# A change to a kernel

A Trainium2 kernel in raw Bass. Each change is traced through the code before it is run; then its result is given, and at the end why.

## The inputs

The reference program's inputs, by name, type and shape:

~~~text
x: float32 [1250, 512]
src: int32 [40000]
dst: int32 [40000]
edge_weight: float32 [40000]
L0_gnn_W_self: float32 [512, 512]
L0_gnn_W_neigh: float32 [512, 512]
L0_gnn_bias: float32 [512]
L0_gnn_gamma: float32 [512]
L0_gnn_beta: float32 [512]
L0_mix_Wq: float32 [512, 512]
L0_mix_bq: float32 [512]
L0_mix_Wk: float32 [512, 512]
L0_mix_bk: float32 [512]
L0_mix_Wv: float32 [512, 512]
L0_mix_bv: float32 [512]
L0_mix_Wo: float32 [512, 512]
L0_mix_bo: float32 [512]
L0_mix_W1: float32 [512, 256]
L0_mix_b1: float32 [256]
L0_mix_W2: float32 [256, 512]
L0_mix_b2: float32 [512]
L0_mix_g1: float32 [512]
L0_mix_be1: float32 [512]
L0_mix_g2: float32 [512]
L0_mix_be2: float32 [512]
L0_ffn_Wg: float32 [512, 16]
L0_ffn_bg: float32 [16]
L0_ffn_We: float32 [16, 512, 512]
L0_ffn_be: float32 [16, 512]
L1_gnn_W_conv: float32 [512, 128]
L1_gnn_b_conv: float32 [128]
L1_gnn_W_lin: float32 [128, 512]
L1_gnn_b_lin: float32 [512]
L1_mix_Wq: float32 [512, 512]
L1_mix_bq: float32 [512]
L1_mix_Wk: float32 [512, 512]
L1_mix_bk: float32 [512]
L1_mix_Wv: float32 [512, 512]
L1_mix_bv: float32 [512]
L1_mix_Wo: float32 [512, 512]
L1_mix_bo: float32 [512]
L1_mix_temperature: float32 [1]
L1_ffn_ln_g: float32 [512]
L1_ffn_ln_b: float32 [512]
L1_ffn_w_r: float32 [8, 512]
L1_ffn_b_r: float32 [8]
L1_ffn_W1: float32 [8, 512, 2048]
L1_ffn_b1: float32 [8, 2048]
L1_ffn_W2: float32 [8, 2048, 512]
L1_ffn_b2: float32 [8, 512]
~~~

## The kernel

This version passes the check below. Parts that the changes do not touch are left out, as marked.

~~~python
from contextlib import ExitStack, contextmanager
import concourse.bass as bass
from concourse import mybir
ALU = mybir.AluOpType
ACT = mybir.ActivationFunctionType
F32 = mybir.dt.float32
F32R = mybir.dt.float32r
I32 = mybir.dt.int32
U32 = mybir.dt.uint32
AX_X = mybir.AxisListType.X
P = 128
D = 512
KD = D // P
NODES = 1250
NT = 125
T = NODES // NT
# ... lines 17 to 31 left out
EXPERTS = 8
# ... lines 33 to 35 left out
SLOT_TILES = (2 * NODES + EXPERTS * (P - 1)) // P
class Steps:
    def __init__(self, engine, semaphore):
        self.engine, self.semaphore = engine, semaphore
        self.before, self.done, self.round, self.per_round = 0, 0, None, 0
# ... lines 41 to 44 left out
    def step(self, instruction):
        instruction.then_inc(self.semaphore, 1)
        self.done += 1
    def settle(self):
        self.engine.wait_ge(self.semaphore, self.count())
    def link(self, instruction):
        self.step(instruction)
        self.settle()
    @contextmanager
    def rounds(self, n, per_round):
        self.before, self.done = self.before + self.done, 0
# ... lines 56 to 59 left out
        self.before, self.done, self.round = self.before + n * per_round, 0, None
def staggered(steps, per_round, first, second, third, n=T, ways=2):
    first(0, 0)
    first(1, 1)
    second(0, 0)
    first(2, 2 % ways)
    second(1, 1)
    third(0, 0)
    rounds = (n - 3) // ways
    with steps.rounds(rounds, per_round) as j:
        for i in range(2, 2 + ways):
            t = j * ways + i
            first(t + 1, (i + 1) % ways)
            second(t, i % ways)
            third(t - 1, (i - 1) % ways)
    for t in range(2 + ways * rounds, n):
        if t + 1 < n:
            first(t + 1, (t + 1) % ways)
        second(t, t % ways)
        third(t - 1, (t - 1) % ways)
    third(n - 1, (n - 1) % ways)
def nothing(t, u):
# ... lines 82 to 84 left out
def tile(a, t):
    return a[0:NT, t, :] if isinstance(t, int) else a[0:NT, bass.ds(t, 1), :].squeeze(1)
# ... lines 87 to 92 left out
class Memory:
# ... lines 94 to 99 left out
    def psum(self, name, shape, dtype=F32):
        return self.stack.enter_context(self.nc.psum_tensor(self.prefix + name, shape, dtype))
# ... lines 102 to 111 left out
class Norm:
# ... lines 113 to 118 left out
    def tile_stats(self, t):
        return self.stats[0:NT, t, :] if isinstance(t, int) else self.stats[0:NT, bass.ds(t, 1), :].squeeze(1)
    def all_stats(self, nc, steps, x):
        with steps.rounds(T // 2, 2) as j:
            for u in range(2):
                t = j * 2 + u
                steps.step(nc.vector.bn_stats(tile(self.stats, t), tile(x, t)))
        steps.settle()
    def variance(self, nc, steps, t=None):
# ... lines 128 to 130 left out
        stats = self.stats[0:NT] if t is None else self.tile_stats(t)
        mean0, mean1, var0, var1 = ((stats[:, :, i] if t is None else stats[:, i:i + 1]) for i in (1, 4, 2, 5))
        steps.step(v.tensor_tensor(mean, mean0, mean1, ALU.add))
        steps.step(v.tensor_tensor(diff, mean0, mean1, ALU.subtract))
        steps.link(v.tensor_tensor(var, var0, var1, ALU.add))
        steps.step(v.tensor_scalar(mean, mean, 0.5, None, ALU.mult))
        steps.step(v.tensor_tensor(diff, diff, diff, ALU.mult))
# ... lines 138 to 152 left out
def edge_positions(nc, A, g):
    with ExitStack() as stack:
# ... lines 155 to 166 left out
        before = m.sb("before", [P, P])
# ... lines 168 to 170 left out
        ps_before, ps_total = m.psum("ps_before", [P, NB]), m.psum("ps_total", [P, NB])
        ps_table = m.psum("ps_table", [P, 2 * NG // 2])
# ... lines 173 to 195 left out
        def _(pool):
            nc.gpsimd.memset(g.ones[:], 1.0).then_inc(made, 1)
            nc.gpsimd.memset(g.ident[:], 0.0).then_inc(made, 1)
# ... lines 199 to 203 left out
            nc.gpsimd.affine_select(out=g.ident[:], in_=g.ident[:], compare_op=ALU.not_equal, fill=1.0, base=0,
# ... lines 205 to 222 left out
        def _(dve):
# ... lines 224 to 227 left out
            c.step(v.memset(ones_e[:], 1.0))
            c.step(v.memset(ones_b[:], 1.0))
            c.step(v.memset(block[:], 0.0))
            c.step(v.memset(rank[:], -1.0))
            c.step(v.tensor_scalar(bucket_i[r, :], dst_i[r, :], 5, None, ALU.logical_shift_right))
# ... lines 233 to 243 left out
            c.step(v.tensor_copy(low[r, :], low_i[r, :]))
# ... lines 245 to 247 left out
            c.step(v.scalar_tensor_tensor(g.records[r, :, 0], block[r, :], -float(NT), src_f, ALU.mult, ALU.add))
            c.step(v.scalar_tensor_tensor(g.records[r, :, 1], block[r, :], float(BUCKET), low[r, :], ALU.mult, ALU.add))
            c.link(v.tensor_copy(high_r[r, :], weight[r, :]))
            c.step(v.tensor_copy(g.records[r, :, 2], high_r[r, :]))
# ... lines 252 to 266 left out
            with c.rounds(NB // 2, 4) as j:
                for u in range(2):
                    c.step(v.tensor_scalar(member[r, u, :], bucket[r, :], bucket_no[r, bass.ds(j * 2 + u, 1)], None,
                                           ALU.is_equal))
                c.settle()
                for u in range(2):
                    c.step(v.tensor_tensor_scan(running[r, u, :], ones_e[r, :], member[r, u, :],
                                                first_rank[r, bass.ds(j * 2 + u, 1)], ALU.mult, ALU.add))
                c.settle()
# ... lines 276 to 281 left out
            c.step(v.tensor_scalar(low_i[r, :], dst_i[r, :], P - 1, None, ALU.bitwise_and))
# ... lines 283 to 288 left out
        def _(pe):
# ... lines 290 to 294 left out
            for h in range(2):
                last = pe.matmul(ps_table[0:1, h * half:(h + 1) * half], group_bucket[0:half, h:h + 1],
                                 g.ident[0:half, 0:half], start=True, stop=True)
            last.then_inc(summed, 1)
class Shared:
    def __init__(self, nc, stack):
        m = Memory(nc, stack)
        self.x, self.xn = m.sb("x_rows", [P, T, D]), m.sb("xn_rows", [P, T, D])
        self.ones, self.ident = m.sb("ones", [P, P]), m.sb("ident", [P, P])
        self.before, self.iota = m.sb("before", [P, P]), m.sb("iota", [P, ONE_HOT])
# ... lines 305 to 320 left out
def flow_attention(nc, A, g):
    with ExitStack() as stack:
# ... lines 323 to 327 left out
        q, k, v_ = (m.sb(n, [P, T, D]) for n in ("q", "k", "v"))
# ... lines 329 to 338 left out
        n1, n2, n3 = Norm(m, "n1"), Norm(m, "n2"), Norm(m, "n3")
        ps_t = m.psum("ps_t", [P, 2, D])
        ps_a, ps_b, ps_c = (m.psum(n, [P, D]) for n in ("ps_a", "ps_b", "ps_c"))
        ps_k, ps_q = m.psum("ps_k", [P, D]), m.psum("ps_q", [P, D])
        ps_e = m.psum("ps_e", [P, HEADS])
        names = ("weights in_ready turned_out turned_ready q_done k_done v_done q_out k_out v_out q_ready k_ready "
                 "sums_done sums_out scaled_ready scaled_used sums2_done sums2_out allocated exponent clipped "
                 "w_ready w_used kv_done kv_out mix_done mix_out x1_ready "
                 "d_in d_turned d_ready d_done d_out f_in f_turned f_ready h_done h_ready f_done f_out chain")
# ... lines 348 to 370 left out
        def _(dve):
# ... lines 372 to 375 left out
            n1.all_stats(nc, c, g.x)
            n1.variance(nc, c)
            with c.rounds(T // 2, 2) as j:
                for u in range(2):
                    t = j * 2 + u
                    c.step(n1.apply(nc, tile(g.xn, t), tile(g.x, t), t))
            c.settle()
            n2.all_stats(nc, c, g.xn)
            n2.variance(nc, c)
            dve.wait_ge(s["weights"], 16 * 16)
            def prepare(t, u):
                dve.wait_ge(s["turned_out"], t + 1)
                c.link(n2.apply(nc, work[r, u, :], tile(g.xn, t), t))
                c.link(v.tensor_tensor(work[r, u, :], work[r, u, :], rows["g1"][r, :], ALU.mult))
                v.tensor_tensor(work[r, u, :], work[r, u, :], rows["be1"][r, :], ALU.add).then_inc(s["in_ready"], 1)
            def add_biases(t, u):
                for name, ps, to in (("q", ps_a, q), ("k", ps_b, k), ("v", ps_c, v_)):
                    dve.wait_ge(s[name + "_done"], t + (3 if name == "v" else 1))
                    v.tensor_tensor(tile(to, t), out(ps), rows["b" + name][r, :], ALU.add).then_inc(s[name + "_out"], 1)
            staggered(c, 4, prepare, add_biases, nothing)
            def softened(ps, to):
                c.step(v.tensor_scalar(to[:], ps[:], FLOW_EPS, None, ALU.add))
            def dots(sink_to, source_to):
                with c.rounds(T // 2, 8) as j:
                    for u in range(2):
                        t = j * 2 + u
                        for buf, a, b_, to in ((work, q, k_sum, sink_to), (work2, k, q_sum, source_to)):
                            c.step(v.scalar_tensor_tensor(buf[r, u, :], tile(a, t), FLOW_EPS, b_[r, :], ALU.add, ALU.mult))
                    c.settle()
                    for u in range(2):
                        t = j * 2 + u
                        for buf, to in ((work, sink_to), (work2, source_to)):
                            c.step(v.reduce_sum(tile(to, t), heads(buf[r, u, :]), AX_X))
                    c.settle()
            dve.wait_ge(s["q_ready"], T)
            dve.wait_ge(s["k_ready"], T)
            dve.wait_ge(s["sums_done"], 1)
            softened(ps_k, k_sum)
            softened(ps_q, q_sum)
            c.settle()
            dots(sink, source)
            c.settle()
            c.step(v.reciprocal(sink[r], sink[r]))
            c.link(v.reciprocal(source[r], source[r]))
            with c.rounds(T // 2, 0) as j:
                for u in range(2):
                    t = j * 2 + u
                    dve.wait_ge(s["scaled_used"], t + 1)
                    v.tensor_tensor(heads(work[r, u, :]), heads(tile(q, t)), over_head(tile(sink, t)),
                                    ALU.mult).then_inc(s["scaled_ready"], 1)
                    v.tensor_tensor(heads(work2[r, u, :]), heads(tile(k, t)), over_head(tile(source, t)),
                                    ALU.mult).then_inc(s["scaled_ready"], 1)
            dve.wait_ge(s["sums2_done"], 1)
            softened(ps_k, k_sum)
            softened(ps_q, q_sum)
            c.settle()
            dots(to_sink, to_source)
            c.settle()
            v.tensor_scalar(to_source[r], to_source[r], -1.0, 1.0, ALU.max, ALU.min).then_inc(s["clipped"], 1)
            dve.wait_ge(s["exponent"], 2)
            c.link(v.tensor_tensor(sink[r], sink[r], to_sink[r], ALU.mult))
            with c.rounds(T // 2, 0) as j:
                for u in range(2):
                    t = j * 2 + u
                    dve.wait_ge(s["w_used"], t + 1)
                    v.tensor_tensor(heads(work[r, u, :]), heads(tile(v_, t)), over_head(tile(share, t)),
                                    ALU.mult).then_inc(s["w_ready"], 1)
            c.step(v.memset(kv_t[:], 0.0))
            dve.wait_ge(s["kv_done"], 1)
            c.link(v.reciprocal(e_sum[r, :], ps_e[r, :]))
            c.link(v.tensor_scalar(e_sum[r, :], e_sum[r, :], float(NODES), None, ALU.mult))
            c.step(v.tensor_tensor(sink[r], sink[r], e_sum[r, :].unsqueeze(1).broadcast_to([NT, T, HEADS]), ALU.mult))
            kv = ps_a[:].rearrange("p (k n) -> p k n", k=KD)
            v.tensor_copy(kv_t[0:DH, :, 0:DH], kv[0:DH, :, 0:DH]).then_inc(s["kv_out"], 1)
            v.tensor_copy(kv_t[DH:P, :, DH:P], kv[DH:P, :, DH:P]).then_inc(s["kv_out"], 1)
            c.settle()
            def scale_q(t, u):
                dve.wait_ge(s["d_turned"], t + 1)
                v.tensor_tensor(heads(work[r, u, :]), heads(tile(q, t)), over_head(tile(sink, t)),
                                ALU.mult).then_inc(s["d_in"], 1)
            def attended(t, u):
# ... lines 457 to 465 stand in the diff
                c.link(n3.apply(nc, work[r, u, :], tile(v_, t), t))
                c.link(v.tensor_tensor(work[r, u, :], work[r, u, :], rows["g2"][r, :], ALU.mult))
                v.tensor_tensor(work[r, u, :], work[r, u, :], rows["be2"][r, :], ALU.add).then_inc(s["f_in"], 1)
            def add_up(t, u):
                c.link(v.tensor_tensor(work2[r, u, :], tile(v_, t), rows["b2"][r, :], ALU.add))
                dve.wait_ge(s["f_done"], t + 3)
                v.tensor_tensor(work2[r, u, :], work2[r, u, :], ps_c[r, :], ALU.add).then_inc(s["f_out"], 1)
                dve.wait_ge(s["f_out"], t + 2)
                c.step(v.tensor_tensor(tile(g.x, t), tile(g.x, t), work2[r, u, :], ALU.add))
            staggered(c, 8, prepare_ff, nothing, add_up)
            c.settle()
        @block.scalar
        def _(act):
            n1.root(nc, act)
            n2.root(nc, act)
            def copy_turned(done, ready, used, t, u):
                act.wait_ge(done, t + 3)
                act.wait_ge(used, t + 1)
                nc.scalar.copy(turned[:, u].rearrange("p k n -> p (k n)"), ps_t[:, u, 0:KD * NT]).then_inc(ready, 1)
            def evacuate(t, u):
                copy_turned(s["turned_out"], s["turned_ready"], s["v_done"], t, u)
            def sigmoids(t, u):
                for name, to in (("q", q), ("k", k)):
                    act.wait_ge(s[name + "_out"], t + 2)
                    nc.scalar.activation(tile(to, t), tile(to, t), ACT.Sigmoid).then_inc(s[name + "_ready"], 1)
            a = Steps(act, s["allocated"])
            staggered(a, 0, evacuate, sigmoids, nothing)
            act.wait_ge(s["clipped"], 1)
            nc.scalar.activation(to_sink[0:NT], to_sink[0:NT], ACT.Sigmoid).then_inc(s["exponent"], 1)
            nc.scalar.activation(share[0:NT], to_source[0:NT], ACT.Exp).then_inc(s["exponent"], 1)
            for i in range(KD):
                act.wait_ge(s["mix_done"], i + 1)
                nc.scalar.copy(mixed_w[:, i, :], (ps_b, ps_c)[i % 2][:]).then_inc(s["mix_out"], 1)
            staggered(a, 0, lambda t, u: copy_turned(s["d_turned"], s["d_ready"], s["d_done"], t, u), nothing, nothing)
            n3.root(nc, act)
            def evacuate_ff(t, u):
                copy_turned(s["f_turned"], s["f_ready"], s["h_done"], t, u)
            def gelu(t, u):
                act.wait_ge(s["h_done"], t + 3)
                act.wait_ge(s["f_done"], t + 1)
                nc.scalar.activation(hidden[:, u, 0, :], ps_a[:, 0:NT], ACT.Gelu, bias=b1[:, 0:1]).then_inc(s["h_ready"], 1)
                nc.scalar.activation(hidden[:, u, 1, :], ps_b[:, 0:NT], ACT.Gelu, bias=b1[:, 1:2]).then_inc(s["h_ready"], 1)
            staggered(a, 0, evacuate_ff, gelu, nothing)
        @block.tensor
        def _(pe):
            for n in ("turned_out", "v_done", "scaled_used", "w_used", "d_turned", "d_done", "f_turned", "h_done", "f_done"):
                pe.sem_inc(s[n], 2)
            pe.sem_inc(s["q_out"], 1)
            pe.sem_inc(s["k_out"], 1)
            pe.sem_inc(s["v_out"], 1)
            pe.sem_inc(s["d_out"], 1)
            pe.sem_inc(s["f_out"], 1)
            pe.sem_inc(s["h_ready"], 2)
            pe.wait_ge(s["weights"], 16 * 16)
            b = Steps(pe, s["allocated"])
            ones = g.ones[0:NT, :]
            def turn(ready, done, source):
                def f(t, u):
                    pe.wait_ge(ready, t + 1)
                    for i in range(KD):
                        last = pe.transpose(ps_t[:, u, i * NT:(i + 1) * NT], source[0:NT, u, i * P:(i + 1) * P],
                                            g.ident[0:NT, 0:NT])
                    last.then_inc(done, 1)
                return f
            def linear(ps, u, weight):
                for i in range(KD):
                    last = pe.matmul(ps[0:NT, :], turned[:, u, i, :], weight[:, i, :], start=(i == 0), stop=(i == KD - 1))
                return last
            def project(t, u):
                pe.wait_ge(s["turned_ready"], t + 1)
                for name, ps in (("q", ps_a), ("k", ps_b), ("v", ps_c)):
                    pe.wait_ge(s[name + "_out"], t + 1)
                    linear(ps, u, w["W" + name]).then_inc(s[name + "_done"], 1)
            def add_sums(t, u):
                pe.wait_ge(s["q_ready"], t + 1)
                pe.matmul(ps_q[:], ones, tile(q, t), start=is_tile(t, 0), stop=is_tile(t, T - 1))
                pe.wait_ge(s["k_ready"], t + 1)
                last = pe.matmul(ps_k[:], ones, tile(k, t), start=is_tile(t, 0), stop=is_tile(t, T - 1))
                if is_tile(t, T - 1):
                    last.then_inc(s["sums_done"], 1)
            staggered(b, 0, turn(s["in_ready"], s["turned_out"], work), project, add_sums)
# ... lines 547 to 554 left out
            staggered(b, 0, nothing, add_scaled, nothing)
# ... lines 556 to 566 left out
            staggered(b, 0, nothing, products, nothing)
# ... lines 568 to 574 left out
            def attend(t, u):
                pe.wait_ge(s["d_ready"], t + 1)
                pe.wait_ge(s["d_out"], t + 1)
                linear(ps_b, u, mixed_w).then_inc(s["d_done"], 1)
            staggered(b, 0, turn(s["d_in"], s["d_turned"], work), attend, nothing)
            pe.wait_ge(s["d_out"], T + 1)
# ... lines 581 to 594 left out
            staggered(b, 0, turn(s["f_in"], s["f_turned"], work), ff_up, ff_down)
def adjacency(nc, g, counts, weights):
# ... lines 597 to 599 left out
    with ExitStack() as stack:
# ... lines 601 to 605 left out
        ps_c, ps_w = m.psum("ps_c", [P, BUFS, 512]), m.psum("ps_w", [P, BUFS, 512])
# ... lines 607 to 621 left out
        def _(pool):
# ... lines 623 to 639 left out
            staggered(Steps(pool, chain), 0, fetch_numbers, build_rows, scale_low, NG, BUFS)
            pool.wait_ge(begun, NG)
        @block.vector
        def _(dve):
# ... lines 644 to 664 left out
            staggered(Steps(dve, chain), 0, build_columns, nothing, add, NG, BUFS)
            dve.wait_ge(added, NG + BUFS)
            for b in range(T):
                own = weights[0:NT, b, b * NT:(b + 1) * NT]
                last = v.tensor_tensor(own, own, g.ident[0:NT, 0:NT], ALU.add)
# ... lines 670 to 672 left out
        def _(act):
# ... lines 674 to 682 left out
            staggered(Steps(act, chain), 0, nothing, scale, nothing, NG, BUFS)
        @block.tensor
        def _(pe):
# ... lines 686 to 700 left out
            staggered(Steps(pe, chain), 0, nothing, product, nothing, NG, BUFS)
def graph_conv_0(nc, A, g, counts, weights):
    with ExitStack() as stack:
# ... lines 704 to 711 left out
        ps_t = m.psum("ps_t", [P, 2, D])
        ps_around = m.psum("ps_around", [P, KD, 256])
        ps_self, ps_neigh = m.psum("ps_self", [P, D]), m.psum("ps_neigh", [P, D])
        ps_degree = m.psum("ps_degree", [P, 2, T])
# ... lines 716 to 726 left out
        def _(pool):
# ... lines 728 to 730 left out
            staggered(Steps(pool, s["used"]), 0, copy, nothing, nothing)
        @block.scalar
        def _(act):
# ... lines 734 to 744 left out
            staggered(Steps(act, s["used"]), 0, evacuate, evacuate_around, root)
# ... lines 746 to 748 left out
        def _(dve):
# ... lines 750 to 758 left out
            def combine(t, u):
# ... lines 760 to 764 left out
                c.link(v.bn_stats(n1.tile_stats(t), tile(h, t)))
# ... lines 766 to 769 left out
                c.step(v.tensor_tensor(tile(g.x, t), tile(g.x, t), tile(h, t), ALU.add))
            staggered(c, 34, nothing, combine, nothing)
# ... lines 772 to 782 left out
            c.settle()
        @block.tensor
        def _(pe):
# ... lines 786 to 796 left out
            def gather_and_turn(t, u):
# ... lines 798 to 806 left out
                for k in range(KD):
                    last = pe.transpose(ps_t[:, u, k * NT:(k + 1) * NT], work[0:NT, u, k * P:(k + 1) * P],
                                        g.ident[0:NT, 0:NT])
# ... lines 810 to 823 left out
            staggered(Steps(pe, s["used"]), 0, gather_and_turn, linears, nothing)
def expert_choice_0(nc, A, g):
    with ExitStack() as stack:
# ... lines 827 to 836 left out
        ps_t, ps_mean = m.psum("ps_t", [P, 2, D]), m.psum("ps_mean", [P, D])
        ps_y, ps_scores = m.psum("ps_y", [P, 2, D]), m.psum("ps_scores", [P, EXPERTS_0])
# ... lines 839 to 852 left out
        def _(pool):
# ... lines 854 to 857 left out
            staggered(Steps(pool, s["used"]), 0, copy, nothing, nothing)
        @block.scalar
        def _(act):
# ... lines 861 to 867 left out
            staggered(Steps(act, s["used"]), 0, evacuate, nothing, nothing)
        @block.vector
        def _(dve):
# ... lines 871 to 873 left out
            n1.all_stats(nc, c, g.x)
# ... lines 875 to 896 left out
            def combine(t, u):
# ... lines 898 to 900 left out
                c.step(v.scalar_tensor_tensor(tile(g.x, t), work_y[r, u, :], top[r, 0:1], tile(g.x, t), ALU.mult, ALU.add))
                c.settle()
            staggered(c, 2, nothing, combine, nothing)
        @block.tensor
        def _(pe):
# ... lines 906 to 912 left out
            staggered(Steps(pe, s["used"]), 0, nothing, add_up, nothing)
            pe.wait_ge(s["logits"], 1)
            pe.matmul(ps_scores[:], spread[:], g.ident[0:EXPERTS_0, 0:EXPERTS_0], start=True, stop=True).then_inc(s["scored"], 1)
            def turn(t, u):
                pe.wait_ge(s["copied"], t + 1)
                for k in range(KD):
                    last = pe.transpose(ps_t[:, u, k * NT:(k + 1) * NT], work[0:NT, u, k * P:(k + 1) * P],
                                        g.ident[0:NT, 0:NT])
# ... lines 921 to 929 left out
            staggered(Steps(pe, s["used"]), 0, turn, linear, nothing)
def layer_1(nc, A, g, weights):
    with ExitStack() as stack:
# ... lines 933 to 941 left out
        qw, kw, both = m.sb("qw", [P, 2, D]), m.sb("kw", [P, 2, D]), m.sb("both", [P, 2, D])
# ... lines 943 to 946 left out
        ps_t = m.psum("ps_t", [P, 2, D])
        ps_q, ps_k, ps_v = (m.psum(n, [P, D]) for n in ("ps_q", "ps_k", "ps_v"))
        ps_conv = m.psum("ps_conv", [P, D])
        ps_around, ps_row = m.psum("ps_around", [P, 2 * NT]), m.psum("ps_row", [P, D])
# ... lines 951 to 969 left out
        def _(dve):
# ... lines 971 to 975 left out
            n1.all_stats(nc, c, g.x)
# ... lines 977 to 980 left out
            def prepare(t, u):
                dve.wait_ge(s["turned_out"], t + 1)
                n1.apply(nc, work[r, u, :], tile(g.x, t), t).then_inc(s["in_ready"], 1)
                c.step(n1.apply(nc, tile(g.xn, t), tile(g.x, t), t))
# ... lines 985 to 990 left out
            def dots(t, u):
                dve.wait_ge(s["q_ready"], t + 1)
                dve.wait_ge(s["k_ready"], t + 1)
                c.step(v.tensor_tensor(both[r, u, :], qw[r, u, :], kw[r, u, :], ALU.mult))
                c.step(v.reduce_sum(tile(q_sum, t), heads(qw[r, u, :]), AX_X))
                c.link(v.reduce_sum(tile(k_sum, t), heads(kw[r, u, :]), AX_X))
                c.link(v.reduce_sum(tile(qk, t), heads(both[r, u, :]), AX_X))
            staggered(c, 10, prepare, add_biases, dots)
            c.settle()
# ... lines 1000 to 1023 left out
            def combine(t, u):
                dve.wait_ge(s["o_done"], t + 3)
                c.step(v.tensor_tensor(both[r, u, :], ps_q[r, :], b_lin[r, :], ALU.add))
# ... lines 1027 to 1031 left out
            staggered(c, 6, attend, nothing, combine)
        @block.scalar
        def _(act):
# ... lines 1035 to 1046 left out
            staggered(a, 0, copy_turned(s["turned_out"], s["turned_ready"], s["conv_done"]), sigmoids, nothing)
# ... lines 1048 to 1056 left out
            staggered(a, 0, turned_o, around_out, nothing)
        @block.tensor
        def _(pe):
            for n in ("turned_out", "conv_done", "o_turned", "o_done"):
                pe.sem_inc(s[n], 2)
            for n in ("q_out", "k_out", "v_out", "conv_out", "o_out"):
                pe.sem_inc(s[n], 1)
            b = Steps(pe, s["used"])
            pe.wait_ge(s["arrived"], 16 * 13)
            pe.wait_ge(s["spread_ready"], 1)
            pe.matmul(ps_row[:], conv_spread[:], w_lin[:], start=True, stop=True).then_inc(s["row_done"], 1)
            def turn(ready, done):
                def f(t, u):
                    pe.wait_ge(ready, t + 1)
                    for k in range(KD):
                        last = pe.transpose(ps_t[:, u, k * NT:(k + 1) * NT], work[0:NT, u, k * P:(k + 1) * P],
                                            g.ident[0:NT, 0:NT])
                    last.then_inc(done, 1)
                return f
            def project(t, u):
                pe.wait_ge(s["turned_ready"], t + 1)
                for name, ps, matrix in (("q", ps_q, w["Wq"]), ("k", ps_k, w["Wk"]), ("v", ps_v, w["Wv"]),
                                         ("conv", ps_conv, w_conv)):
                    pe.wait_ge(s[name + "_out"], t + 1)
                    for k in range(KD):
                        last = pe.matmul(ps[0:NT, 0:GCN] if name == "conv" else ps[0:NT, :], turned[:, u, k, :],
                                         matrix[:, k, :], start=(k == 0), stop=(k == KD - 1))
                    last.then_inc(s[name + "_done"], 1)
            staggered(b, 0, turn(s["in_ready"], s["turned_out"]), project, nothing)
            pe.wait_ge(s["conv_out"], T + 1)
            turn_o = turn(s["o_in"], s["o_turned"])
            def gather_and_turn(t, u):
                if u == 0:
                    for k in range(T):
                        into = weights[0:NT, k, t * NT:(t + 2) * NT] if isinstance(t, int) \
                            else weights[0:NT, k, bass.ds(t * NT, 2 * NT)]
                        last = pe.matmul(ps_around[:], conv[0:NT, k, :], into, start=(k == 0), stop=(k == T - 1))
                    last.then_inc(s["around_done"], 2)
                turn_o(t, u)
            def outputs(t, u):
                pe.wait_ge(s["o_ready"], t + 1)
                pe.wait_ge(s["o_out"], t + 1)
                if u == 0:
                    pe.wait_ge(s["around_ready"], t + 2)
                for k in range(KD):
                    pe.matmul(ps_q[0:NT, :], turned[:, u, k, :], w["Wo"][:, k, :], start=(k == 0), stop=(k == KD - 1))
                pe.matmul(ps_k[0:NT, :], around[:, u * NT:(u + 1) * NT], w_lin[:], start=True,
                          stop=True).then_inc(s["o_done"], 1)
            staggered(b, 0, gather_and_turn, outputs, nothing)
FT = DFF // P
FC = DFF // D
HALF = KD * DFF
class Experts:
    def __init__(self, nc, A, stack):
        m = Memory(nc, stack, "ex_")
        self.up, self.down = A["L1_ffn_W1"], A["L1_ffn_W2"]
        self.weights = m.sb("weights", [P, 2 * 2 * HALF])
        self.b1 = m.sb("b1", [P, EXPERTS * FT])
        self.ends = m.sb("ends", [P, EXPERTS], I32)
        self.expert_of, self.buffer_of = m.sb("expert_of", [P, SLOT_TILES], I32), m.sb("buffer_of", [P, SLOT_TILES], I32)
        self.loaded = {(u, part): m.sem(f"loaded{u}_{part}") for u in range(2) for part in ("up", "down")}
    def load(self, sp, e, u):
        up, down = (w[e] if isinstance(e, int) else w[bass.ds(e, 1)].squeeze(0) for w in (self.up, self.down))
        at = 2 * u * HALF
        sp.dma_start(self.weights[:, at:at + HALF].rearrange("p (k f) -> p k f", k=KD),
                     up.rearrange("(k p) f -> p k f", p=P)).then_inc(self.loaded[u, "up"], 16)
        sp.dma_start(self.weights[:, at + HALF:at + 2 * HALF].rearrange("p (f d) -> p f d", f=FT),
                     down.rearrange("(f p) d -> p f d", p=P)).then_inc(self.loaded[u, "down"], 16)
def routing(nc, A, g, x):
    with ExitStack() as stack:
        m = Memory(nc, stack, "ro_")
        router, router_b = m.sb("router", [P, KD, EXPERTS]), m.sb("router_b", [P, EXPERTS])
        ln_g, ln_b = m.sb("ln_g", [P, D]), m.sb("ln_b", [P, D])
        b1_rows, b2 = m.sb("b1_rows", [P, P]), m.sb("b2", [EXPERTS, D])
        work, turned = m.sb("work", [P, 2, D]), m.sb("turned", [P, 2, KD, NT])
        logits, equal, place, chosen, slot, gate_row, *pick = (m.sb(n, [P, T, EXPERTS]) for n in (
            "logits", "equal", "place", "chosen", "slot", "gate_row", "pick0", "pick1"))
        top = [m.sb("top0", [P, T]), m.sb("top1", [P, T])]
        least, odds = m.sb("least", [P, T]), m.sb("odds", [P, T])
        in_tiles, ends, first_slot = (m.sb(n, [P, EXPERTS]) for n in ("in_tiles", "ends", "first_slot"))
        in_tiles_i = m.sb("in_tiles_i", [P, EXPERTS], I32)
        before_tile = m.sb("before_tile", [P, T + 1, EXPERTS])
        past = m.sb("past", [P, SLOT_TILES, EXPERTS])
        tile_expert = m.sb("tile_expert", [P, SLOT_TILES])
        gates_t = m.sb("gates_t", [EXPERTS, 2, NT])
# ... lines 1142 to 1148 stand in the diff
        block = stack.enter_context(nc.Block())
        @block.sync
        def _(sp):
            load_matrix(sp, router, A["L1_ffn_w_r"], s["arrived"])
            load_row(sp, router_b, A["L1_ffn_b_r"], s["arrived"])
            load_row(sp, ln_g, A["L1_ffn_ln_g"], s["arrived"])
            load_row(sp, ln_b, A["L1_ffn_ln_b"], s["arrived"])
            sp.dma_start(b1_rows[:], A["L1_ffn_b1"].rearrange("e (f p) -> (e f) p", p=P)).then_inc(s["arrived"], 16)
            sp.dma_start(b2[:], A["L1_ffn_b2"]).then_inc(s["arrived"], 16)
            x.load(sp, 0, 0)
            x.load(sp, 1, 1)
            sp.wait_ge(s["arrived"], 16 * 6)
        @block.gpsimd
        def _(pool):
            def copy(t, u):
                pool.wait_ge(s["turned_out"], t + 1)
                pool.wait_ge(s["normed"], t + 1)
                nc.gpsimd.tensor_copy(work[0:NT, u, :], tile(g.xn, t)).then_inc(s["in_ready"], 1)
            staggered(Steps(pool, s["used"]), 0, copy, nothing, nothing)
            pool.wait_ge(s["slots_ready"], 2)
            for n in range(2):
                for t in range(T):
                    nc.gpsimd.indirect_dma_start(
                        g.slot_rows, bass.IndirectOffsetOnAxis(ap=g.slots[0:NT, n, t:t + 1], axis=0),
                        g.xn[0:NT, t, :], None).then_inc(g.rows_scattered, 16)
            pool.wait_ge(g.rows_scattered, 16 * 2 * T)
        @block.vector
        def _(dve):
            v = nc.vector
            c = Steps(dve, s["chain"])
            r = slice(0, NT)
            n1.all_stats(nc, c, g.x)
            n1.variance(nc, c)
            with c.rounds(T // 2, 4) as j:
                for u in range(2):
                    c.step(n1.apply(nc, tile(g.xn, j * 2 + u), tile(g.x, j * 2 + u), j * 2 + u))
                c.settle()
                for u in range(2):
                    t = j * 2 + u
                    c.step(v.tensor_tensor(tile(g.x, t), tile(g.x, t), tile(g.xn, t), ALU.add))
            c.settle()
            n2.all_stats(nc, c, g.xn)
            n2.variance(nc, c)
            dve.wait_ge(s["arrived"], 16 * 6)
            with c.rounds(T // 2, 4) as j:
                for u in range(2):
                    t = j * 2 + u
                    c.link(n2.apply(nc, tile(g.xn, t), tile(g.xn, t), t))
                    c.link(v.tensor_tensor(tile(g.xn, t), tile(g.xn, t), ln_g[r, :], ALU.mult))
                    v.tensor_tensor(tile(g.xn, t), tile(g.xn, t), ln_b[r, :], ALU.add).then_inc(s["normed"], 1)
            c.step(v.memset(before_tile[:, 0, :], 0.0))
            dve.wait_ge(s["logits_done"], T + 2)
            all_ = [NT, T, EXPERTS]
            c.link(v.tensor_tensor(logits[r], ps_logits[r], router_b[r, :].unsqueeze(1).broadcast_to(all_), ALU.add))
            numbers = g.iota[r, 0:EXPERTS].unsqueeze(1).broadcast_to(all_)
            for n in range(2):
                c.link(v.tensor_reduce(top[n][r, :], logits[r], AX_X, ALU.max))
                c.link(v.tensor_tensor(equal[r], logits[r], top[n][r, :].unsqueeze(2).broadcast_to(all_), ALU.is_equal))
                c.link(v.scalar_tensor_tensor(place[r], equal[r], -float(EXPERTS), numbers, ALU.mult, ALU.add))
                c.link(v.tensor_reduce(least[r, :], place[r], AX_X, ALU.min))
                c.link(v.tensor_tensor(pick[n][r], place[r], least[r, :].unsqueeze(2).broadcast_to(all_), ALU.is_equal))
                if n == 0:
                    c.link(v.scalar_tensor_tensor(logits[r], pick[n][r], -3e38, logits[r], ALU.mult, ALU.add))
            v.tensor_tensor(chosen[r], pick[0][r], pick[1][r], ALU.add).then_inc(s["picked"], 1)
            v.tensor_tensor(odds[r, :], top[1][r, :], top[0][r, :], ALU.subtract).then_inc(s["odds_in"], 1)
            dve.wait_ge(s["counted"], 2)
            for t in range(T):
                c.link(v.tensor_tensor(before_tile[:, t + 1, :], before_tile[:, t, :], ps_counts[:, 1, t, :], ALU.add))
            c.link(v.tensor_scalar(in_tiles[:], before_tile[:, T, :], float(P - 1), None, ALU.add))
            c.link(v.tensor_copy(in_tiles_i[:], in_tiles[:]))
            c.link(v.tensor_scalar(in_tiles_i[:], in_tiles_i[:], 7, None, ALU.logical_shift_right))
            c.link(v.tensor_copy(in_tiles[:], in_tiles_i[:]))
            c.link(v.tensor_tensor_scan(ends[:], g.ones[:, 0:EXPERTS], in_tiles[:], 0.0, ALU.mult, ALU.add))
            c.step(v.tensor_copy(x.ends[:], ends[:]))
            c.link(v.tensor_tensor(first_slot[:], ends[:], in_tiles[:], ALU.subtract))
            c.link(v.tensor_scalar(first_slot[:], first_slot[:], float(P), None, ALU.mult))
            c.link(v.tensor_tensor(slot[r], before_tile[r, 0:T, :], first_slot[r, :].unsqueeze(1).broadcast_to(all_), ALU.add))
            c.link(v.tensor_tensor(slot[r], slot[r], ps_counts[r, 0], ALU.add))
            for n in range(2):
                c.link(v.tensor_tensor(place[r], slot[r], pick[n][r], ALU.mult))
                c.link(v.reduce_sum(least[r, :], place[r], AX_X))
                v.tensor_copy(g.slots[r, n, :], least[r, :]).then_inc(s["slots_ready"], 1)
                dve.wait_ge(s["slots_ready"], n + 1)
            tiles = [P, SLOT_TILES, EXPERTS]
            c.link(v.tensor_tensor(past[:], ends[:].unsqueeze(1).broadcast_to(tiles),
                                   g.iota[:, 0:SLOT_TILES].unsqueeze(2).broadcast_to(tiles), ALU.is_le))
            c.link(v.reduce_sum(tile_expert[:], past[:], AX_X))
            c.link(v.tensor_scalar(tile_expert[:], tile_expert[:], float(EXPERTS - 1), None, ALU.min))
            c.link(v.tensor_copy(x.expert_of[:], tile_expert[:]))
            c.link(v.tensor_scalar(x.buffer_of[:], x.expert_of[:], 1, None, ALU.bitwise_and))
            dve.wait_ge(s["odds_ready"], 1)
            c.link(v.tensor_scalar(g.gates[r, 0, :], odds[r, :], 1.0, None, ALU.add))
            c.link(v.reciprocal(g.gates[r, 0, :], g.gates[r, 0, :]))
            c.link(v.tensor_tensor(g.gates[r, 1, :], odds[r, :], g.gates[r, 0, :], ALU.mult))
# ... lines 1243 to 1251 stand in the diff
        @block.scalar
        def _(act):
            n1.root(nc, act)
            n2.root(nc, act)
            act.wait_ge(s["b1_turned"], 1)
            nc.scalar.copy(x.b1[:], ps_b1[:]).then_inc(s["b1_ready"], 1)
            def evacuate(t, u):
                act.wait_ge(s["turned_out"], t + 3)
                act.wait_ge(s["logits_done"], t + 1)
                nc.scalar.copy(turned[:, u].rearrange("p k n -> p (k n)"), ps_t[:, u, 0:KD * NT]).then_inc(s["turned_ready"], 1)
            staggered(Steps(act, s["used"]), 0, evacuate, nothing, nothing)
            act.wait_ge(s["odds_in"], 1)
            nc.scalar.activation(odds[0:NT, :], odds[0:NT, :], ACT.Exp).then_inc(s["odds_ready"], 1)
            act.wait_ge(s["b1_ready"], 1)
        @block.tensor
        def _(pe):
            for n in ("turned_out", "logits_done"):
                pe.sem_inc(s[n], 2)
            pe.wait_ge(s["arrived"], 16 * 6)
            pe.transpose(ps_b1[:], b1_rows[:], g.ident[:]).then_inc(s["b1_turned"], 1)
            def turn(t, u):
                pe.wait_ge(s["in_ready"], t + 1)
                for k in range(KD):
                    last = pe.transpose(ps_t[:, u, k * NT:(k + 1) * NT], work[0:NT, u, k * P:(k + 1) * P],
                                        g.ident[0:NT, 0:NT])
                last.then_inc(s["turned_out"], 1)
            def score(t, u):
                pe.wait_ge(s["turned_ready"], t + 1)
                for k in range(KD):
                    last = pe.matmul(tile(ps_logits, t), turned[:, u, k, :], router[:, k, :], start=(k == 0), stop=(k == KD - 1))
                last.then_inc(s["logits_done"], 1)
            staggered(Steps(pe, s["used"]), 0, turn, score, nothing)
            pe.wait_ge(s["picked"], 1)
            picked = chosen[0:NT].rearrange("p t e -> p (t e)")
            pe.matmul(ps_counts[0:NT, 0].rearrange("p t e -> p (t e)"), g.before[0:NT, 0:NT], picked, start=True,
                      stop=True).then_inc(s["counted"], 1)
# ... lines 1288 to 1296 stand in the diff
                pe.matmul(ps_bias[0:NT, :], gates_t[:, t % 2, :], b2[:], start=True, stop=True).then_inc(s["bias_done"], 1)
def expert_tiles(nc, g, x):
    with ExitStack() as stack:
        m = Memory(nc, stack, "et_")
        turned, hidden_t = m.sb("turned", [P, KD, P]), m.sb("hidden_t", [P, FT, P])
        rows_in, y = g.xn[:, 0, :], g.xn[:, 1, :]
        ps_t, ps_y = m.psum("ps_t", [P, D]), m.psum("ps_y", [P, D])
        ps_h = m.psum("ps_h", [P, 2, KD, P])
        names = ("weights_ready rows_loaded rows_turned rows_ready up_done hidden_ready tiles_done y_out y_stored finished")
        s = {n: m.sem(n) for n in names.split()}
        block = stack.enter_context(nc.Block())
        out_rows = g.slot_out.rearrange("(n p) d -> n p d", p=P)
        in_rows = g.slot_rows.rearrange("(n p) d -> n p d", p=P)
        def entry(engine, table, t, most):
            return engine.value_load(table[0:1, bass.ds(t, 1)], min_val=0, max_val=most)
        def last_end(engine):
            return engine.value_load(x.ends[0:1, EXPERTS - 1:EXPERTS], min_val=0, max_val=SLOT_TILES)
        @contextmanager
        def used_tiles(engine):
            total = last_end(engine)
            with engine.Fori(0, SLOT_TILES) as t:
                with engine.If(t < total):
                    yield t
        @block.sync
        def _(sp):
            with sp.Fori(0, EXPERTS // 2 - 1) as j:
                for u in range(2):
                    last_tile = sp.value_load(x.ends[0:1, bass.ds(j * 2 + u, 1)], min_val=0, max_val=SLOT_TILES)
                    sp.wait_ge(s["tiles_done"], last_tile + 1)
                    x.load(sp, j * 2 + (u + 2), u)
        @block.gpsimd
        def _(pool):
            for e in range(EXPERTS):
                for part in ("up", "down"):
                    pool.wait_ge(x.loaded[e % 2, part], 16 * (e // 2 + 1))
                    pool.sem_inc(s["weights_ready"], 1)
            pool.wait_ge(s["weights_ready"], 2 * EXPERTS)
        @block.vector
        def _(dve):
            def move_turned(t):
                dve.wait_ge(s["rows_turned"], t + 1)
                nc.vector.tensor_copy(turned[:].rearrange("p k n -> p (k n)"), ps_t[:]).then_inc(s["rows_ready"], 1)
            move_turned(0)
            with used_tiles(dve) as t:
                move_turned(t + 1)
                dve.wait_ge(s["tiles_done"], t + 2)
                dve.wait_ge(s["y_stored"], t * 16 + 16)
                nc.vector.tensor_copy(y, ps_y[:]).then_inc(s["y_out"], 1)
        @block.scalar
        def _(act):
            def load_rows(t):
                act.dma_start(rows_in, in_rows[t] if isinstance(t, int) else in_rows[bass.ds(t, 1)].squeeze(0)
                              ).then_inc(s["rows_loaded"], 16)
            load_rows(0)
            act.wait_ge(s["rows_turned"], 1)
            load_rows(1)
            with used_tiles(act) as t:
                e = entry(act, x.expert_of, t, EXPERTS - 1)
                act.wait_ge(s["tiles_done"], t + 1)
                for f in range(FC):
                    act.wait_ge(s["up_done"], t * FC + (f + 1))
                    for i in range(KD):
                        last = nc.scalar.activation(hidden_t[:, f * KD + i, :], ps_h[:, f % 2, i, :],
                                                    ACT.Gelu, bias=x.b1[:, bass.ds(e * FT + (f * KD + i), 1)])
                    last.then_inc(s["hidden_ready"], 1)
                act.wait_ge(s["rows_turned"], t + 2)
                load_rows(t + 2)
                act.wait_ge(s["y_out"], t + 2)
                act.dma_start(out_rows[bass.ds(t, 1)].squeeze(0), y).then_inc(s["y_stored"], 16)
            act.wait_ge(s["y_stored"], last_end(act) * 16 + 16)
            act.sem_inc(s["finished"], 1)
            act.wait_ge(s["rows_loaded"], last_end(act) * 16 + 32)
            act.sem_inc(s["finished"], 1)
            act.wait_ge(s["finished"], 2)
        @block.tensor
        def _(pe):
            pe.sem_inc(s["hidden_ready"], 2)
            pe.sem_inc(s["tiles_done"], 1)
            pe.sem_inc(s["y_out"], 1)
            pe.sem_inc(s["y_stored"], 16)
            def turn_rows(t):
                pe.wait_ge(s["rows_loaded"], t * 16 + 16)
                for k in range(KD):
                    last = pe.transpose(ps_t[:, k * P:(k + 1) * P], rows_in[:, k * P:(k + 1) * P], g.ident[:])
                last.then_inc(s["rows_turned"], 1)
            turn_rows(0)
            with used_tiles(pe) as t:
                e = entry(pe, x.expert_of, t, EXPERTS - 1)
# ... lines 1385 to 1470 left out
~~~

## The check

Each version is built for the chip and then run in the instruction-level simulator with its race detector on. The run must end, and the outputs must be finite and agree with the reference within bounds. A version can fail by a data race, a semaphore race, a deadlock, NaN or inf, wrong values, a read of memory that it has not written, or a refusal by the build. The simulator fills memory that was never written with NaN and refuses most reads of bytes that still belong to an earlier tile.

## Change 1, to the kernel above

~~~diff
--- before.py
+++ after.py
@@ -457,9 +457,10 @@
                 dve.wait_ge(s["d_done"], t + 3)
                 c.link(v.tensor_tensor(work2[r, u, :], out(ps_b), rows["bo"][r, :], ALU.add))
                 v.tensor_tensor(tile(v_, t), work2[r, u, :], tile(g.xn, t), ALU.add).then_inc(s["d_out"], 1)
-            staggered(c, 2, scale_q, attended, nothing)
-            dve.wait_ge(s["d_out"], T + 1)
-            n3.all_stats(nc, c, v_)
+                dve.wait_ge(s["d_out"], t + 2)
+                c.step(v.bn_stats(n3.tile_stats(t), tile(v_, t)))
+            staggered(c, 4, scale_q, attended, nothing)
+            c.settle()
             n3.variance(nc, c)
             def prepare_ff(t, u):
                 dve.wait_ge(s["f_turned"], t + 1)
@@ -1142,7 +1143,7 @@
         n1, n2 = Norm(m, "n1"), Norm(m, "n2")
         ps_t = m.psum("ps_t", [P, 2, D])
         ps_logits, ps_counts, ps_b1 = m.psum("ps_logits", [P, T, EXPERTS]), m.psum("ps_counts", [P, 2, T, EXPERTS]), m.psum("ps_b1", [P, P])
-        ps_gates, ps_bias = m.psum("ps_gates", [P, NT]), m.psum("ps_bias", [P, D])
+        ps_gates, ps_bias = m.psum("ps_gates", [P, 2, NT]), m.psum("ps_bias", [P, D])
         names = ("arrived normed in_ready turned_out turned_ready logits_done b1_turned b1_ready picked counted odds_in "
                  "odds_ready gates_in gates_turned gates_ready bias_done bias_out slots_ready chain used")
         s = {n: m.sem(n) for n in names.split()}
@@ -1243,9 +1244,13 @@
             c.step(v.tensor_tensor(place[r], pick[0][r], g.gates[r, 0, :].unsqueeze(2).broadcast_to(all_), ALU.mult))
             c.link(v.tensor_tensor(equal[r], pick[1][r], g.gates[r, 1, :].unsqueeze(2).broadcast_to(all_), ALU.mult))
             v.tensor_tensor(gate_row[r], place[r], equal[r], ALU.add).then_inc(s["gates_in"], 1)
+            def move_gates(t):
+                dve.wait_ge(s["gates_turned"], t + 1)
+                v.tensor_copy(gates_t[:, t % 2, :], ps_gates[0:EXPERTS, t % 2, :]).then_inc(s["gates_ready"], 1)
+            move_gates(0)
             for t in range(T):
-                dve.wait_ge(s["gates_turned"], t + 1)
-                v.tensor_copy(gates_t[:, t % 2, :], ps_gates[0:EXPERTS, :]).then_inc(s["gates_ready"], 1)
+                if t + 1 < T:
+                    move_gates(t + 1)
                 dve.wait_ge(s["bias_done"], t + 1)
                 v.tensor_tensor(g.x[r, t, :], g.x[r, t, :], ps_bias[r, :], ALU.add).then_inc(s["bias_out"], 1)
             dve.wait_ge(s["bias_out"], T)
@@ -1288,9 +1293,15 @@
             pe.matmul(ps_counts[:, 1].rearrange("p t e -> p (t e)"), g.ones[0:NT, :], picked, start=True,
                       stop=True).then_inc(s["counted"], 1)
             pe.wait_ge(s["gates_in"], 1)
+            def turn_gates(t):
+                pe.matmul(ps_gates[0:EXPERTS, t % 2, :], gate_row[0:NT, t, :], g.ident[0:NT, 0:NT], start=True,
+                          stop=True).then_inc(s["gates_turned"], 1)
+            turn_gates(0)
             for t in range(T):
-                pe.matmul(ps_gates[0:EXPERTS, :], gate_row[0:NT, t, :], g.ident[0:NT, 0:NT], start=True,
-                          stop=True).then_inc(s["gates_turned"], 1)
+                if t:
+                    pe.wait_ge(s["gates_ready"], t)
+                if t + 1 < T:
+                    turn_gates(t + 1)
                 pe.wait_ge(s["gates_ready"], t + 1)
                 if t:
                     pe.wait_ge(s["bias_out"], t)
~~~

### Trace

1. The hunks in order.
   - Hunk 1, `flow_attention`, DVE: `attended` gains `dve.wait_ge(s["d_out"], t + 2)` and a stepped `bn_stats` from `v_` into `n3.stats`. `per_round` goes from 2 to 4. The wait for `T + 1` and `n3.all_stats` are removed, and `c.settle()` is added.
   - Hunk 2, `routing`: `ps_gates` goes from [P, NT] to [P, 2, NT].
   - Hunk 3, DVE of `routing`: `move_gates(t)` copies `ps_gates[0:8, t % 2, :]` to `gates_t[:, t % 2, :]` and runs one tile ahead of the bias add.
   - Hunk 4, PE of `routing`: `turn_gates(t)` writes `ps_gates[0:8, t % 2, :]` one tile ahead, with a wait on `gates_ready >= t` for t > 0.

2. Hunk 1, chain count. Each `attended` now has one `c.link` (1 increment) and one `c.step` (1 increment). `scale_q` steps nothing on `c`. With T = 10, `staggered` calls `second(0)` and `second(1)` before the loop (4 increments), then (10 - 3)//2 = 3 rounds of two calls, 4 increments each, for t = 2..7, then t = 8 and 9. The 4 passed as `per_round` matches, so `settle` inside a round waits for the true count.

3. Hunk 1, data order. Does `bn_stats` read `tile(v_, t)` before the add has written it? The Trainium skill's VectorE page says the DRAIN does not make a same-engine read-after-write safe, so a wait is needed. `d_out` starts with `pe.sem_inc(s["d_out"], 1)`, and the add of tile t brings it to t + 2. For t = 0 the wait is 2, for t = 5 it is 7, for t = 9 it is 11. Each wait needs every increment issued so far, the PE's one included, so no partial set of increments meets it. The read is ordered by that wait.

4. Hunk 1, removed waits. The old `d_out >= T + 1` is 11, the same value that the last `attended` now waits for. `c.settle()` covers the last `bn_stats` before `n3.variance` reads `stats`. The PE's own `pe.wait_ge(s["d_out"], T + 1)` still sees 11. `n3.stats` is a Norm's own buffer under its own name, written by tile index, and all ten tiles are written. The body of `Norm.__init__` is left out, but `tile_stats(t)` is the same view that `all_stats` wrote. The first hunk holds.

5. Hunk 2, space. A partition of `ps_gates` now takes 2 * 125 * 4 = 1000 bytes, under one 2048-byte bank. The old tensor took 500 bytes. Counted by bank, the tensors are `ps_t` 2, `ps_logits` 1, `ps_counts` 1, `ps_b1` 1, `ps_gates` 1, `ps_bias` 1, which is 7 of 8. The growth adds no bank. Slot 0 lies at bytes 0..499 of the tensor and slot 1 at 500..999. A [P, 2, D] tensor such as `ps_t` gives each slot its own bank; [P, 2, NT] does not.

6. Hunks 3 and 4, progress. Can the two engines block each other?
   - PE: `turn_gates(0)` makes `gates_turned` 1. At t = 0, `turn_gates(1)` makes it 2, then PE waits `gates_ready >= 1`.
   - DVE: `move_gates(0)` needs 1 and makes `gates_ready` 1. `move_gates(1)` needs `gates_turned` 2, which needs nothing from DVE. Then DVE waits `bias_done >= 1`.
   - PE issues the bias product, `bias_done` 1; DVE adds, `bias_out` 1. At t = 1, PE waits `gates_ready >= 1`, runs `turn_gates(2)`, then waits `gates_ready >= 2` and `bias_out >= 1`.
   - At t = 9 both skip the look-ahead; PE waits `gates_ready` 9, then 10, and `bias_out` 9. All are reached, so there is no cycle.

7. Reuse of bytes. `turn_gates(t + 1)` overwrites the slot of tile t - 1, whose copy is `gates_ready` number t, and PE waits for exactly t. `move_gates(t + 1)` overwrites the `gates_t` half that bias product t - 1 reads; DVE waited for `bias_done >= t` in the trip before. `ps_bias` is still guarded by `bias_out >= t`. At byte level, nothing is overwritten early, and `start=True` clears bits in the bank but no data, with each product a complete group. Values would be right.

8. Bank level. Can PE write `ps_gates` while DVE reads it? First trip:
   - `turn_gates(0)` completes and increments `gates_turned` to 1. DVE passes `dve.wait_ge(s["gates_turned"], t + 1)` with t = 0 and reads `ps_gates[0:8, 0, :]`.
   - PE at t = 0 skips `if t:` and issues `turn_gates(1)`, which writes `ps_gates[0:8, 1, :]`. No wait stands between the two products.
   - DVE's wait for 1 does not cover product 1, and PE waits for `gates_ready >= 1` only after issuing it. The write and the read are unordered in both directions.
   - Both touch partitions 0..7, quadrant 0, of the same 2 KiB bank.
   The Trainium skill's PSUM page says that a TensorE write and a VectorE read of one bank and quadrant at once raise `PSUM_COLLISION`, disjoint columns included, and that the guard has to be by bank and quadrant.

9. Middle and last trips. At t = 4, PE has waited for `gates_ready >= 4` (copy 3 done) and issues `turn_gates(5)` into slot 1. DVE's `move_gates(4)` reads slot 0 and needs only `gates_turned >= 5`, already met by product 4. PE's wait for `gates_ready >= 5` comes after product 5. Could the bias handshake separate them? PE issues product 5 before its wait for `bias_out >= 4`, so it does not. At t = 8, product 9 stands the same way against copy 8. In the old code, product t + 1 came after `pe.wait_ge(s["gates_ready"], t + 1)`, so write and read always alternated. That order is gone in every trip.

10. Operand legality. The `ps_gates` slices are fp32 PSUM outputs of 125 columns within one bank. The DVE copy takes PSUM to SBUF with one input. Both are allowed, and `gates_t` has 8 partitions to match.

11. Weighing. The statistics move is ordered and counted correctly, and the routing loops end with correct byte-level reuse. The one fault is that the two halves of `ps_gates` share a bank, while the look-ahead lets PE write one half as DVE reads the other. No semaphore orders the pair on any schedule, from `turn_gates(1)` against `move_gates(0)` on. The forecast is a data race reported as a PSUM bank conflict, with doubt only about whether the detector works by bank or by byte.

Verdict before the run: it fails with a data race (chance of passing: 14 in 100).

### Result

The version failed with a data race.

~~~text
PsumBankConflict: PSUM bank conflict (core 0): DVE READ(ro_ps_gates) and the earlier PE WRITE(ro_ps_gates) both use PSUM bank 5, partitions 0-31, and nothing orders them: the earlier instruction is PE instruction #2751 and engine DVE is only synchronized with PE instructions through #2750.
Prior Instruction I-7038 :  PE Matmult out=[dt.float32@ro_ps_gates_set+125:[[250, 8], [1, 125]]] in=[dt.float32@ident_set:[[128, 125], [1, 125]], dt.float32@ro_gate_row_set+8:[[80, 125], [1, 8]]] start_tensor_calc=True stop_tensor_calc=True tile_size=(128, 32) tile_position=(0, 0)  update:S[ro_gates_turned]++1
Current Instruction I-6852 : DVE TensorCopy wait:S[ro_gates_turned]>=1 out=[dt.float32@ro_gates_t_set:[[250, 8], [1, 125]]] in=[dt.float32@ro_ps_gates_set:[[250, 8], [1, 125]]]  update:S[ro_gates_ready]++1
~~~

## Trying a fix

Step 8 found this. DVE's TensorCopy waits for ro_gates_turned >= 1, so it is synchronized through PE #2750; Matmult #2751 writes the slot at ro_ps_gates+125 in the same bank 5, partitions 0-31. The look-ahead needs one bank per slot, and step 5 leaves one spare.

~~~diff
--- before.py
+++ after.py
@@ -1144,5 +1144,5 @@
         ps_t = m.psum("ps_t", [P, 2, D])
         ps_logits, ps_counts, ps_b1 = m.psum("ps_logits", [P, T, EXPERTS]), m.psum("ps_counts", [P, 2, T, EXPERTS]), m.psum("ps_b1", [P, P])
-        ps_gates, ps_bias = m.psum("ps_gates", [P, 2, NT]), m.psum("ps_bias", [P, D])
+        ps_gates, ps_bias = m.psum("ps_gates", [P, 2, D]), m.psum("ps_bias", [P, D])
         names = ("arrived normed in_ready turned_out turned_ready logits_done b1_turned b1_ready picked counted odds_in "
                  "odds_ready gates_in gates_turned gates_ready bias_done bias_out slots_ready chain used")
@@ -1247,5 +1247,5 @@
             def move_gates(t):
                 dve.wait_ge(s["gates_turned"], t + 1)
-                v.tensor_copy(gates_t[:, t % 2, :], ps_gates[0:EXPERTS, t % 2, :]).then_inc(s["gates_ready"], 1)
+                v.tensor_copy(gates_t[:, t % 2, :], ps_gates[0:EXPERTS, t % 2, 0:NT]).then_inc(s["gates_ready"], 1)
             move_gates(0)
             for t in range(T):
@@ -1295,5 +1295,5 @@
             pe.wait_ge(s["gates_in"], 1)
             def turn_gates(t):
-                pe.matmul(ps_gates[0:EXPERTS, t % 2, :], gate_row[0:NT, t, :], g.ident[0:NT, 0:NT], start=True,
+                pe.matmul(ps_gates[0:EXPERTS, t % 2, 0:NT], gate_row[0:NT, t, :], g.ident[0:NT, 0:NT], start=True,
                           stop=True).then_inc(s["gates_turned"], 1)
             turn_gates(0)
~~~

Each slot now spans 2048 bytes, so product t + 1 and copy t use different banks. Reuse of a bank by product t + 1 follows copy t - 1 through gates_ready >= t. Both accesses keep 125 columns. The new risk is space: PSUM comes to exactly 8 of 8 banks, as in flow_attention and layer_1. Semaphore counts do not change. A hidden second fault elsewhere looks unlikely. Chance of passing: 93 in 100.

The patched version passed the check.

The pass confirms that one bank per slot closes the conflict and that 8 of 8 banks fit; the patched version was not run on a chip. The patch cures the fault and keeps the look-ahead and its overlap, at the cost of the spare bank. A wait for `gates_ready >= t + 1` before `turn_gates(t + 1)` would also order the pair, without that overlap. No run tested the statistics hunk alone.

## Why change 1 failed

The deciding rule is on the Trainium skill's PSUM page and in the message: order different engines by bank and quadrant, not by address. Before the change, PE's wait for the copy of tile t stood between the two gate products, so one bank was enough.

On a chip the PSUM page gives `PSUM_COLLISION`, status 1004 and mostly wrong read data when the accesses overlap. Whether they would overlap here was not run.

The trace in hindsight. The forecast was right. Step 8 decided it, after step 5 had put both slots in one bank. Step 5's layout also agrees with the message: two banks for `ps_t`, then one each for `ps_logits`, `ps_counts` and `ps_b1`, puts `ps_gates` in bank 5.

Step 9 overstates in "That order is gone in every trip": `if t + 1 < T` issues no product at t = 9, so it is gone in nine trips, 0 to 8.

The open doubt, whether the detector works by bank or by byte, is settled for different engines in PSUM, as PE and DVE here: it works by bank and 32 partitions. Step 4 leaned lightly on the left-out `Norm.__init__`. The patched version keeps the statistics change.

To carry over. When a PSUM tensor is split into two slots so that PE can write one while DVE reads the other, compute the bytes per slot and check that each slot has its own 2 KiB bank, or that semaphores order every PE write against every DVE read in the shared bank and quadrant.
